# Audio tower on raw engine streams: expert-queue and result stages moved one step earlier on the vector engine, with a parameterised unroll and a shorter step schedule

A Trainium2 kernel in raw Bass, reviewed for correctness before it was run.

## The reference

~~~python
import numpy as np
import jax
import jax.numpy as jnp
def _softmax(x, axis=-1):
    return jax.nn.softmax(x, axis=axis)
def _gelu(x):
    return jax.nn.gelu(x, approximate=True)
def _silu(x):
    return jax.nn.silu(x)
def _sigmoid(x):
    return jax.nn.sigmoid(x)
def _layernorm(x, axis=-1, eps=1e-05):
    m = jnp.mean(x, axis=axis, keepdims=True)
    v = jnp.var(x, axis=axis, keepdims=True)
    return (x - m) / jnp.sqrt(v + eps)
def _scatter_add(tgt, idx, src, axis=0):
    return tgt.at[idx].add(src)
def _segment_sum(src, seg, n):
    return jax.ops.segment_sum(src, seg, n)
kernel_name = 'mk_audio_tower_d1_tok_aud1d1024_r4_9935ac'
def setup_inputs(seed: int=0):
    np.random.seed(seed)
    _w = jnp.asarray
    def _rec_inputs():
        import jax
        import jax.numpy as jnp
        _rk = jax.random.key(seed)
        x = -0.000392918 + 0.999932 * jax.random.normal(jax.random.fold_in(_rk, 1), (64, 4000), jnp.float32)
        return x
    x = _rec_inputs()
    def _L0_tok_setup():
        import jax, jax.numpy as jnp
        import numpy as np
        FRAME_SIZE = 256
        HOP_LENGTH = 64
        HIDDEN_DIM = 256
        BATCH = 32
        SIGNAL_LEN = 131072
        key = jax.random.key(seed)
        k1, k2 = jax.random.split(key)
        audio = jax.random.normal(k1, (BATCH, SIGNAL_LEN), dtype=jnp.float32)
        W = jax.random.normal(k2, (FRAME_SIZE, HIDDEN_DIM), dtype=jnp.float32) * 0.02
        b = jnp.zeros((HIDDEN_DIM,), dtype=jnp.float32)
        return {'audio': audio, 'W': W, 'b': b}
    _L0_tok_all = _L0_tok_setup()
    _L0_tok_in = {k: v for k, v in _L0_tok_all.items() if k in ('W', 'b')}
    del _L0_tok_all
    def _L0_attn_setup():
        import jax, jax.numpy as jnp
        import numpy as np
        from math import sqrt
        EMBED = 256
        HEADS = 16
        key = jax.random.key(seed)
        k1, k2, k3, k4, k5 = jax.random.split(key, 5)
        x = jax.random.normal(k1, (2, 512, EMBED), dtype=jnp.float32)
        s = 1.0 / sqrt(EMBED)
        W_qkv = jax.random.normal(k2, (EMBED, 3 * EMBED), dtype=jnp.float32) * s
        b_qkv = jax.random.normal(k3, (3 * EMBED,), dtype=jnp.float32) * 0.01
        W_out = jax.random.normal(k4, (EMBED, EMBED), dtype=jnp.float32) * s
        b_out = jax.random.normal(k5, (EMBED,), dtype=jnp.float32) * 0.01
        return {'x': x, 'W_qkv': W_qkv, 'b_qkv': b_qkv, 'W_out': W_out, 'b_out': b_out}
    _L0_attn_all = _L0_attn_setup()
    _L0_attn_in = {k: v for k, v in _L0_attn_all.items() if k in ('W_qkv', 'b_qkv', 'W_out', 'b_out')}
    del _L0_attn_all
    def _L0_ffn_setup():
        import jax, jax.numpy as jnp
        import numpy as np
        EXPERT_NUM = 8
        CAPACITY = 100
        key = jax.random.key(seed)
        k1, k2, k3 = jax.random.split(key, 3)
        B, S, H, E = (8, 512, 256, EXPERT_NUM)
        x = jax.random.normal(k1, (B, S, H), dtype=jnp.float32)
        w_gate = jax.random.normal(k2, (H, E), dtype=jnp.float32) * 0.02
        w_expert = jax.random.normal(k3, (H, H), dtype=jnp.float32) * 0.02
        b_expert = jnp.zeros((H,), dtype=jnp.float32)
        return {'x': x, 'w_gate': w_gate, 'w_expert': w_expert, 'b_expert': b_expert}
    _L0_ffn_all = _L0_ffn_setup()
    _L0_ffn_in = {k: v for k, v in _L0_ffn_all.items() if k in ('w_gate', 'w_expert', 'b_expert')}
    del _L0_ffn_all
    return {'x': x, 'L0_tok_W': _L0_tok_in['W'], 'L0_tok_b': _L0_tok_in['b'], 'L0_attn_W_qkv': _L0_attn_in['W_qkv'], 'L0_attn_b_qkv': _L0_attn_in['b_qkv'], 'L0_attn_W_out': _L0_attn_in['W_out'], 'L0_attn_b_out': _L0_attn_in['b_out'], 'L0_ffn_w_gate': _L0_ffn_in['w_gate'], 'L0_ffn_w_expert': _L0_ffn_in['w_expert'], 'L0_ffn_b_expert': _L0_ffn_in['b_expert']}
def reference(x, L0_tok_W, L0_tok_b, L0_attn_W_qkv, L0_attn_b_qkv, L0_attn_W_out, L0_attn_b_out, L0_ffn_w_gate, L0_ffn_w_expert, L0_ffn_b_expert):
    import jax
    import jax.numpy as jnp
    def _L0_tok_ref(audio, W, b):
        import jax, jax.numpy as jnp
        import numpy as np
        FRAME_SIZE = 256
        HOP_LENGTH = 64
        HIDDEN_DIM = 256
        BATCH = 32
        SIGNAL_LEN = 131072
        signal_length = audio.shape[1]
        num_frames = (signal_length - FRAME_SIZE) // HOP_LENGTH + 1
        indices = jnp.arange(FRAME_SIZE)[None, :] + jnp.arange(num_frames)[:, None] * HOP_LENGTH
        frames = audio[:, indices]
        window = jnp.hanning(FRAME_SIZE).astype(audio.dtype)
        frames = frames * window[None, None, :]
        out = jnp.einsum('bnf,fh->bnh', frames, W) + b
        return out
    def _L0_attn_ref(x, W_qkv, b_qkv, W_out, b_out):
        import jax, jax.numpy as jnp
        import numpy as np
        from math import sqrt
        EMBED = 256
        HEADS = 16
        B, N, E = x.shape
        H = HEADS
        d = E // H
        qkv = x @ W_qkv + b_qkv
        q, k, v = jnp.split(qkv, 3, axis=2)
        q = q.reshape(B, N, H, d)
        k = k.reshape(B, N, H, d)
        v = v.reshape(B, N, H, d)
        energy = jnp.einsum('bqhe,bkhe->bqhk', q, k)
        attn = jax.nn.softmax(energy, axis=-1) / sqrt(E)
        out = jnp.einsum('bihv,bvhd->bihd', attn, v)
        out = out.reshape(B, N, E)
        return out @ W_out + b_out
    def _L0_ffn_ref(x, w_gate, w_expert, b_expert):
        import jax, jax.numpy as jnp
        import numpy as np
        EXPERT_NUM = 8
        CAPACITY = 100
        B, S, H = x.shape
        E, C = (EXPERT_NUM, CAPACITY)
        hs = x.reshape(-1, H)
        logits = hs @ w_gate
        probs = jax.nn.softmax(logits, axis=1)
        best = jnp.argmax(probs, axis=1)
        mask = jax.nn.one_hot(best, E, dtype=jnp.int32)
        gate = jnp.sum(probs * mask.astype(probs.dtype), axis=1)
        locations = jnp.cumsum(mask, axis=0) - 1
        mask = mask * (locations < C).astype(jnp.int32)
        loc_sum = jnp.sum(locations * mask, axis=1)
        new_gates = gate[:, None] * mask.astype(probs.dtype)
        loc_oh = jax.nn.one_hot(loc_sum, C, dtype=probs.dtype)
        combine = new_gates[:, :, None] * loc_oh[:, None, :]
        dispatch = (combine != 0).astype(hs.dtype)
        dispatched = jnp.einsum('tec,th->ech', dispatch, hs).reshape(E * C, H)
        expert_out = dispatched @ w_expert + b_expert
        combined = combine.reshape(-1, E * C) @ expert_out
        return combined.reshape(B, S, H)
    h = _L0_tok_ref(x, L0_tok_W, L0_tok_b)
    h = h + _L0_attn_ref(_layernorm(h, axis=-1), L0_attn_W_qkv, L0_attn_b_qkv, L0_attn_W_out, L0_attn_b_out)
    h = h + _L0_ffn_ref(_layernorm(h, axis=-1), L0_ffn_w_gate, L0_ffn_w_expert, L0_ffn_b_expert)
    return h
_drawn_inputs = setup_inputs
def setup_inputs(seed=0):
    import zlib
    import numpy as np
    out = dict(_drawn_inputs(seed))
    spreads = {'L0_tok_b': (0.0, 0.1), 'L0_ffn_b_expert': (0.0, 0.1)}
    factors = {'L0_attn_b_qkv': 7.913}
    for name, (base, spread) in spreads.items():
        noise = np.random.default_rng([zlib.crc32(name.encode()), seed]).standard_normal(out[name].shape)
        drawn = base * np.exp(spread * noise) if base else spread * noise
        out[name] = jnp.asarray(drawn.astype(out[name].dtype))
    for name, factor in factors.items():
        out[name] = (out[name] * factor).astype(out[name].dtype)
    return out
~~~

## The kernel before

This version passed the check below.

~~~python
from contextlib import ExitStack
import concourse.bass as bass
from concourse import mybir
F32 = mybir.dt.float32
BF16 = mybir.dt.bfloat16
ALU = mybir.AluOpType
ACT = mybir.ActivationFunctionType
AX = mybir.AxisListType
BATCH, SAMPLES = 64, 4000
FRAME, HOP, HID = 256, 64, 256
HEADS, HD = 16, 16
EXPERTS, CAPACITY = 8, 100
TOK = (SAMPLES - FRAME) // HOP + 1
BLOCKS = TOK + 2
PAIRS = BATCH // 2
HALF = 64
P = 128
KC = HID // P
HG = HEADS // KC
HP = HEADS // 2
EPS = 1e-5
class Pair:
    def __init__(self, i, c):
        self.static = isinstance(i, int)
        self.i, self.c = i, c
        self.n = 2 * i + c
        self.par = c % 2
        self.half = i + c // 2
    def exists(self):
        return not self.static or 0 <= self.n < PAIRS
    def __add__(self, k):
        return Pair(self.i, self.c + k)
    def __sub__(self, k):
        return Pair(self.i, self.c - k)
LOOP_FROM, LOOP_TO = 6, PAIRS - 6
FIRST_STEP, LAST_STEP = -6, PAIRS + 2
def steps(eng, step):
    for t in range(FIRST_STEP, LOOP_FROM):
        step(Pair(0, t))
    with eng.Fori(0, (LOOP_TO - LOOP_FROM) // 2) as i:
        step(Pair(i, LOOP_FROM))
        step(Pair(i, LOOP_FROM + 1))
    for t in range(LOOP_TO, LAST_STEP + 1):
        step(Pair(0, t))
def after(eng, sem, pair, each=1):
    if pair.exists():
        eng.wait_ge(sem, (pair.n + 1) * each)
def after_latest(eng, *events):
    for sem, pair, each in events:
        if pair.exists():
            after(eng, sem, pair, each)
            return
def after_dma(eng, sems, pair, count):
    if pair.exists():
        eng.wait_ge(sems[pair.par], (pair.half + 1) * 16 * count)
def audio_tower(nc, x, tok_w, tok_b, w_qkv, b_qkv, w_out, b_out, w_gate, w_expert, b_expert,
                window, ident_in, order_in, out):
    with ExitStack() as ctx:
        def sb(name, shape, dt=F32):
            return ctx.enter_context(nc.sbuf_tensor(name, shape, dt))
        def ps(name, shape, dt=F32):
            return ctx.enter_context(nc.psum_tensor(name, shape, dt))
        def sem(name):
            return ctx.enter_context(nc.semaphore(name))
        ident = sb("ident", [P, P])
        order_f = sb("order_f", [P, 2 * P + EXPERTS])
        order = sb("order", [P, 2 * P], BF16)
        rank = order_f[:, 2 * P:2 * P + EXPERTS]
        win = sb("win", [P, KC])
        wtok = sb("wtok", [P, KC, HID])
        wqkv = sb("wqkv", [P, KC, 3 * HID])
        wout = sb("wout", [P, KC, HID])
        wffn = sb("wffn", [P, KC, HID + EXPERTS])
        tokb = sb("tokb", [P, HID])
        expb = sb("expb", [P, HID])
        outb = sb("outb", [P, HID])
        qkvb = sb("qkvb", [P, 3 * KC])
        qkb, vb = qkvb[:, 0:2 * KC], qkvb[:, 2 * KC:3 * KC]
        vb_wide = sb("vb_wide", [P, KC, P])
        sums_of = sb("sums_of", [P, 2 * HD])
        eps = sb("eps", [P, 1])
        half_exp = sb("half_exp", [P, 1])
        blk = [sb(f"blk{j}", [P, P]) for j in range(2)]
        blkT = [sb(f"blkT{j}", [P, P + 4]) for j in range(2)]
        h = [sb(f"h{j}", [P, HID]) for j in range(2)]
        xn = [sb(f"xn{j}", [P, HID]) for j in range(2)]
        xnT = [sb(f"xnT{j}", [P, KC, P]) for j in range(2)]
        qk = [sb(f"qk{j}", [P, 2 * KC, P]) for j in range(2)]
        kdiag = [sb(f"kdiag{j}", [P, KC * 2, HG, TOK]) for j in range(2)]
        vdiag = [sb(f"vdiag{j}", [P, 2, HP, 2 * HD]) for j in range(2)]
        top = [sb(f"top{j}", [P, HEADS]) for j in range(2)]
        shifted = [sb(f"shifted{j}", [P, HEADS, TOK]) for j in range(2)]
        prob = [sb(f"prob{j}", [P, HEADS, HALF]) for j in range(2)]
        probT = [sb(f"probT{j}", [P, HP, P]) for j in range(2)]
        rsum = [sb(f"rsum{j}", [P, KC, P]) for j in range(2)]
        attT = [sb(f"attT{j}", [P, KC, P]) for j in range(2)]
        h2 = [sb(f"h2_{j}", [P, HID]) for j in range(2)]
        xn2 = [sb(f"xn2_{j}", [P, HID]) for j in range(2)]
        xn2T = [sb(f"xn2T{j}", [P, KC, P]) for j in range(2)]
        y_raw = [sb(f"y_raw{j}", [P, HID + EXPERTS]) for j in range(2)]
        y = [sb(f"y{j}", [P, HID]) for j in range(2)]
        res = [sb(f"res{j}", [P, HID]) for j in range(2)]
        stat = [[sb(f"stat{l}_{j}", [P, 6]) for j in range(2)] for l in range(2)]
        mv = [[sb(f"mv{l}_{j}", [P, 2]) for j in range(2)] for l in range(2)]
        veps = [[sb(f"veps{l}_{j}", [P, 1]) for j in range(2)] for l in range(2)]
        rstd = [[sb(f"rstd{l}_{j}", [P, 1]) for j in range(2)] for l in range(2)]
        resid = sb("resid", [P, PAIRS * HID])
        gtop = [sb(f"gtop{j}", [P, 1]) for j in range(2)]
        glog = [sb(f"glog{j}", [P, EXPERTS]) for j in range(2)]
        gexp = [sb(f"gexp{j}", [P, EXPERTS]) for j in range(2)]
        gsum = [sb(f"gsum{j}", [P, 1]) for j in range(2)]
        gate = [sb(f"gate{j}", [P, 1]) for j in range(2)]
        ghit = [sb(f"ghit{j}", [P, EXPERTS]) for j in range(2)]
        gbest = [sb(f"gbest{j}", [P, 1]) for j in range(2)]
        mask = [sb(f"mask{j}", [P, EXPERTS], BF16) for j in range(2)]
        place = [sb(f"place{j}", [P, EXPERTS]) for j in range(2)]
        keep8 = [sb(f"keep8_{j}", [P, EXPERTS]) for j in range(2)]
        kept = [sb(f"kept{j}", [P, 1]) for j in range(2)]
        weight = [sb(f"weight{j}", [P, 1]) for j in range(2)]
        carry = sb("carry", [P, EXPERTS])
        ps_s = ps("ps_s", [P, KC, 512])
        ps_pT = ps("ps_pT", [P, HP, P])
        ps_qk = ps("ps_qk", [P, 2 * KC, P])
        ps_t = ps("ps_t", [P, 512])
        ps_p = ps("ps_p", [P, 512])
        ps_o = ps("ps_o", [P, 2, KC, P])
        s_w_tok = sem("s_w_tok")
        s_w_qkv = sem("s_w_qkv")
        s_w_out = sem("s_w_out")
        s_w_ffn = sem("s_w_ffn")
        s_blocks = [sem(f"s_blocks{j}") for j in range(2)]
        s_kdiag = [sem(f"s_kdiag{j}") for j in range(2)]
        s_stored = [sem(f"s_stored{j}") for j in range(2)]
        s_zeroed = sem("s_zeroed")
        s_wtok = sem("s_wtok")
        s_order = sem("s_order")
        s_vb_wide = sem("s_vb_wide")
        s_vb_mm = sem("s_vb_mm")
        s_outb = sem("s_outb")
        blkT_done = sem("blkT_done")
        tok_done = sem("tok_done")
        xnT_done = sem("xnT_done")
        qk_done = sem("qk_done")
        v_done = sem("v_done")
        score_done = sem("score_done")
        pT_done = sem("pT_done")
        pv_done = sem("pv_done")
        out_done = sem("out_done")
        xn2T_done = sem("xn2T_done")
        ffn_done = sem("ffn_done")
        count_done = sem("count_done")
        blkT_ready = sem("blkT_ready")
        xnT_ready = sem("xnT_ready")
        v_ready = sem("v_ready")
        prob_ready = sem("prob_ready")
        pT_ready = sem("pT_ready")
        xn2T_ready = sem("xn2T_ready")
        gsum_ready = sem("gsum_ready")
        qk_ready = sem("qk_ready")
        y_raw_ready = sem("y_raw_ready")
        h_ready = sem("h_ready")
        stat_ready = [sem(f"stat_ready{l}") for l in range(2)]
        mv_ready = [sem(f"mv_ready{l}") for l in range(2)]
        xn_ready = sem("xn_ready")
        top_ready = sem("top_ready")
        shifted_ready = sem("shifted_ready")
        rsum_ready = sem("rsum_ready")
        att_ready = sem("att_ready")
        h2_ready = sem("h2_ready")
        xn2_ready = sem("xn2_ready")
        gtop_ready = sem("gtop_ready")
        glog_ready = sem("glog_ready")
        ghit_ready = sem("ghit_ready")
        gbest_ready = sem("gbest_ready")
        mask_ready = sem("mask_ready")
        gate_ready = sem("gate_ready")
        place_ready = sem("place_ready")
        kept_ready = sem("kept_ready")
        weight_ready = sem("weight_ready")
        carry_ready = sem("carry_ready")
        res_ready = sem("res_ready")
        veps_ready = [sem(f"veps_ready{l}") for l in range(2)]
        rstd_ready = [sem(f"rstd_ready{l}") for l in range(2)]
        resid_ready = sem("resid_ready")
        y_ready = sem("y_ready")
        block = ctx.enter_context(nc.Block())
        def row(v):
            return bass.AP(tensor=v.tensor, offset=v.offset, ap=[[0, P], [1, v.shape[0]]])
        @block.sync
        def _(sp):
            loads = [
                (s_w_tok, wtok[:], tok_w.rearrange("(c p) n -> p c n", p=P)),
                (s_w_tok, ident[:], ident_in),
                (s_w_tok, win[:], window),
                (s_w_tok, tokb[:], row(tok_b)),
                (s_w_qkv, wqkv[:], w_qkv.rearrange("(c p) n -> p c n", p=P)),
                (s_w_qkv, qkvb[:], b_qkv),
                (s_w_out, wout[:], w_out.rearrange("(c p) n -> p c n", p=P)),
                (s_w_out, outb[:], row(b_out)),
                (s_w_ffn, wffn[:, :, 0:HID], w_expert.rearrange("(c p) n -> p c n", p=P)),
                (s_w_ffn, wffn[:, :, HID:], w_gate.rearrange("(c p) n -> p c n", p=P)),
                (s_w_ffn, expb[:], row(b_expert)),
                (s_w_ffn, order_f[:], order_in),
            ]
            def load_blocks(u):
                after(sp, blkT_done, u - 2)
                for b in range(2):
                    src = x[0:1, 0:P]
                    src = bass.AP(tensor=src.tensor, offset=(2 * u.n + b) * SAMPLES, ap=[[HOP, BLOCKS], [1, P]])
                    sp.dma_start(blk[u.par][HALF * b:HALF * b + BLOCKS, :], src).then_inc(s_blocks[u.par], 16)
            def spread_k(u):
                after(sp, qk_ready, u, 2 * KC)
                after(sp, score_done, u - 2, KC)
                for hh in range(HG):
                    rows = slice(HD * hh, HD * hh + HD)
                    src = qk[u.par][rows, KC:2 * KC, :].rearrange("p c (b n) -> p (c b) n", b=2)[:, :, 0:TOK]
                    sp.dma_start(kdiag[u.par][rows, :, hh, :], src).then_inc(s_kdiag[u.par], 16)
            def store(u):
                after(sp, res_ready, u)
                for b in range(2):
                    dst = bass.AP(tensor=out.tensor, offset=(2 * u.n + b) * TOK * HID, ap=[[HID, TOK], [1, HID]])
                    sp.dma_start(dst, res[u.par][HALF * b:HALF * b + TOK, :]).then_inc(s_stored[u.par], 16)
            sp.wait_ge(s_zeroed, 1)
            first = True
            def step(t):
                nonlocal first
                if (t - 3).exists():
                    store(t - 3)
                if (t + 2).exists():
                    if t.static and t.n == -2:
                        sp.wait_ge(s_zeroed, 2)
                    spread_k(t + 2)
                if (t + 6).exists():
                    load_blocks(t + 6)
                if first:
                    for landed, dst, src in loads:
                        sp.dma_start(dst, src).then_inc(landed, 16)
                    first = False
            steps(sp, step)
            for j in range(2):
                sp.wait_ge(s_stored[j], PAIRS // 2 * 2 * 16)
        @block.gpsimd
        def _(pool):
            for t_ in blk:
                last = nc.gpsimd.memset(t_[:], 0.0)
            last.then_inc(s_zeroed, 1)
            for t_ in kdiag:
                last = nc.gpsimd.memset(t_[:], 0.0)
            last.then_inc(s_zeroed, 1)
            nc.gpsimd.memset(eps[:], EPS)
            nc.gpsimd.memset(half_exp[:], -0.5)
            for t_ in blkT + vdiag + prob + [carry, sums_of]:
                last = nc.gpsimd.memset(t_[:], 0.0)
            last.then_inc(s_zeroed, 1)
            pool.wait_ge(s_zeroed, 3)
            def inverse_deviation(l, u):
                after(pool, mv_ready[l], u)
                nc.gpsimd.tensor_tensor(veps[l][u.par][:], mv[l][u.par][:, 1:2], eps[:], ALU.add).then_inc(veps_ready[l], 1)
                after(pool, veps_ready[l], u)
                nc.gpsimd.tensor_tensor(rstd[l][u.par][:], veps[l][u.par][:], half_exp[:], ALU.pow).then_inc(rstd_ready[l], 1)
            def attention_residual(u):
                if u.static and u.n == 0:
                    pool.wait_ge(s_outb, 1)
                after(pool, h_ready, u)
                nc.gpsimd.tensor_tensor(resid[:, bass.ds(u.n * HID, HID)], h[u.par][:], outb[:], ALU.add).then_inc(resid_ready, 1)
            def expert_bias(u):
                after(pool, y_raw_ready, u)
                after(pool, res_ready, u - 2)
                nc.gpsimd.tensor_tensor(y[u.par][:], y_raw[u.par][:, 0:HID], expb[:], ALU.add).then_inc(y_ready, 1)
            def step(t):
                if (t - 2).exists():
                    expert_bias(t - 2)
                if (t - 1).exists():
                    inverse_deviation(1, t - 1)
                if (t + 3).exists():
                    inverse_deviation(0, t + 3)
                    attention_residual(t + 3)
            steps(pool, step)
        @block.scalar
        def _(act):
            act.wait_ge(s_zeroed, 3)
            def transposed_xn2(u):
                after(act, xn2T_done, u)
                after(act, ffn_done, u - 2)
                nc.scalar.copy(xn2T[u.par][:], ps_t[:, 0:HID]).then_inc(xn2T_ready, 1)
            def exponentials(u):
                after(act, shifted_ready, u, KC)
                after(act, pT_done, u - 2, KC)
                nc.scalar.activation(prob[u.par][:, :, 0:TOK], shifted[u.par][:], ACT.Exp).then_inc(prob_ready, 1)
            def values(u):
                after(act, v_done, u)
                after(act, pv_done, u - 2)
                for r in range(2):
                    rows = slice(HALF * r, HALF * r + HALF)
                    nc.scalar.copy(vdiag[u.par][rows, :, :, HD * r:HD * r + HD],
                                   ps_t[rows, 0:HID].rearrange("k (b p d) -> k b p d", b=2, d=HD)).then_inc(v_ready, 1)
            def queries_keys(u):
                after(act, qk_done, u)
                after(act, score_done, u - 2, KC)
                after_dma(act, s_kdiag, u - 2, HG)
                for m in range(2 * KC):
                    nc.scalar.activation(qk[u.par][:, m, :], ps_qk[:, m, :], ACT.Identity, bias=qkb[:, m:m + 1]).then_inc(qk_ready, 1)
            def expert(u):
                after(act, ffn_done, u)
                after(act, y_ready, u - 2)
                after(act, glog_ready, u - 2)
                nc.scalar.copy(y_raw[u.par][:], ps_p[:, 0:HID + EXPERTS]).then_inc(y_raw_ready, 1)
            def gate_sum(u):
                after(act, glog_ready, u)
                nc.scalar.activation(gexp[u.par][:], glog[u.par][:], ACT.Exp, accum_out=gsum[u.par][:]).then_inc(gsum_ready, 1)
            def transposed_blocks(u):
                after(act, blkT_done, u)
                after(act, tok_done, u - 2)
                nc.scalar.copy(blkT[u.par][:, 0:P], ps_t[:, 0:P]).then_inc(blkT_ready, 1)
            def transposed_probs(u):
                after(act, pv_done, u - 2)
                for g in range(KC):
                    if u.exists():
                        act.wait_ge(pT_done, u.n * KC + g + 1)
                    part = slice(g * HP // KC, (g + 1) * HP // KC)
                    nc.scalar.copy(probT[u.par][:, part, :], ps_pT[:, part, :]).then_inc(pT_ready, 1)
            def transposed_xn(u):
                after(act, xnT_done, u)
                after(act, v_done, u - 2)
                nc.scalar.copy(xnT[u.par][:], ps_t[:, 0:HID]).then_inc(xnT_ready, 1)
            def step(t):
                if (t + 2).exists():
                    transposed_xn(t + 2)
                if (t - 2).exists():
                    expert(t - 2)
                if t.exists():
                    exponentials(t)
                if (t + 2).exists():
                    queries_keys(t + 2)
                if (t + 1).exists():
                    values(t + 1)
                if (t - 2).exists():
                    gate_sum(t - 2)
                if t.exists():
                    transposed_probs(t)
                if (t + 4).exists():
                    transposed_blocks(t + 4)
                if (t - 1).exists():
                    transposed_xn2(t - 1)
            steps(act, step)
        @block.vector
        def _(dve):
            def window_weights():
                dve.wait_ge(s_w_tok, 4 * 16)
                for c in range(KC):
                    nc.vector.tensor_scalar(wtok[:, c, :], wtok[:, c, :], win[:, c:c + 1], None, ALU.mult).then_inc(s_wtok, 1)
            def value_bias():
                dve.wait_ge(s_w_qkv, 2 * 16)
                dve.wait_ge(s_zeroed, 3)
                for c in range(KC):
                    nc.vector.tensor_scalar(vb_wide[:, c, :], vb[:, c:c + 1].to_broadcast([P, P]), 1.0 / HID ** 0.5, None, ALU.mult).then_inc(s_vb_wide, 1)
                for r in range(2):
                    last = nc.vector.memset(sums_of[HALF * r:HALF * r + TOK, HD * r:HD * r + HD], HID ** 0.5)
                last.then_inc(s_vb_wide, 1)
            def output_bias():
                dve.wait_ge(s_w_out, 2 * 16)
                dve.wait_ge(s_vb_mm, 1)
                nc.vector.tensor_tensor(outb[:], ps_p[:, 0:HID], outb[:], ALU.add).then_inc(s_outb, 1)
            def token_order():
                dve.wait_ge(s_w_ffn, 4 * 16)
                nc.vector.tensor_copy(order[:], order_f[:, 0:2 * P]).then_inc(s_order, 1)
            def aggregate(l, u):
                nc.vector.bn_aggr(mv[l][u.par][:], stat[l][u.par][:]).then_inc(mv_ready[l], 1)
            def residual(u):
                after(dve, res_ready, u - 2)
                after(dve, out_done, u)
                after(dve, resid_ready, u)
                nc.vector.tensor_tensor(h2[u.par][:], ps_p[:, 0:HID], resid[:, bass.ds(u.n * HID, HID)], ALU.add).then_inc(h2_ready, 1)
                after(dve, h2_ready, u)
                nc.vector.bn_stats(stat[1][u.par][:], h2[u.par][:]).then_inc(stat_ready[1], 1)
            def normalize2(u):
                after(dve, rstd_ready[1], u)
                after(dve, xn2T_done, u - 2)
                nc.vector.tensor_scalar(xn2[u.par][:], h2[u.par][:], mv[1][u.par][:, 0:1], rstd[1][u.par][:], ALU.subtract, ALU.mult).then_inc(xn2_ready, 1)
            def gate_value(u):
                after(dve, gsum_ready, u)
                nc.vector.reciprocal(gate[u.par][:], gsum[u.par][:]).then_inc(gate_ready, 1)
            def queue_places(u):
                j = u.par
                after(dve, count_done, u)
                after(dve, carry_ready, u - 1)
                nc.vector.tensor_tensor(place[j][:], ps_qk[:, 0, 0:EXPERTS], carry[:], ALU.add).then_inc(place_ready, 1)
                nc.vector.tensor_tensor(carry[:], ps_qk[:, 0, EXPERTS:2 * EXPERTS], carry[:], ALU.add).then_inc(carry_ready, 1)
            def gate_weight(u):
                j = u.par
                after(dve, place_ready, u)
                nc.vector.scalar_tensor_tensor(keep8[j][:], place[j][:], float(CAPACITY), mask[j][:], ALU.is_le, ALU.mult,
                                               accum_out=kept[j][:]).then_inc(kept_ready, 1)
                after(dve, kept_ready, u)
                after(dve, gate_ready, u)
                nc.vector.tensor_tensor(weight[j][:], kept[j][:], gate[j][:], ALU.mult).then_inc(weight_ready, 1)
            def result(u):
                after(dve, weight_ready, u)
                after(dve, y_ready, u)
                after_dma(dve, s_stored, u - 2, 2)
                nc.vector.scalar_tensor_tensor(res[u.par][:], y[u.par][:], weight[u.par][:], h2[u.par][:], ALU.mult, ALU.add).then_inc(res_ready, 1)
            def maximum(u, g):
                dve.wait_ge(score_done, u.n * KC + g + 1)
                nc.vector.tensor_reduce(top[u.par][:, g * HG:(g + 1) * HG],
                                        ps_s[:, g, 0:HG * TOK].rearrange("q (h k) -> q h k", h=HG), AX.X, ALU.max).then_inc(top_ready, 1)
            def shift(u, g):
                dve.wait_ge(top_ready, u.n * KC + g + 1)
                part = slice(g * HG, (g + 1) * HG)
                nc.vector.tensor_tensor(shifted[u.par][:, part, :], ps_s[:, g, 0:HG * TOK].rearrange("q (h k) -> q h k", h=HG),
                                        top[u.par][:, part].unsqueeze(2).to_broadcast([P, HG, TOK]), ALU.subtract).then_inc(shifted_ready, 1)
            def logits(u):
                j = u.par
                after(dve, y_raw_ready, u)
                nc.vector.tensor_reduce(gtop[j][:], y_raw[j][:, HID:], AX.X, ALU.max).then_inc(gtop_ready, 1)
                after(dve, gtop_ready, u)
                nc.vector.tensor_scalar(glog[j][:], y_raw[j][:, HID:], gtop[j][:], None, ALU.subtract).then_inc(glog_ready, 1)
            def best_expert(u):
                j = u.par
                after(dve, glog_ready, u)
                nc.vector.scalar_tensor_tensor(ghit[j][:], glog[j][:], 0.0, rank, ALU.is_ge, ALU.mult).then_inc(ghit_ready, 1)
                after(dve, ghit_ready, u)
                nc.vector.tensor_reduce(gbest[j][:], ghit[j][:], AX.X, ALU.max).then_inc(gbest_ready, 1)
                after(dve, gbest_ready, u)
                nc.vector.tensor_scalar(mask[j][:], rank, gbest[j][:], None, ALU.is_equal).then_inc(mask_ready, 1)
            def tokens(u):
                after(dve, tok_done, u)
                after(dve, resid_ready, u - 2)
                nc.vector.tensor_tensor(h[u.par][:], ps_p[:, 0:HID], tokb[:], ALU.add).then_inc(h_ready, 1)
                after(dve, h_ready, u)
                nc.vector.bn_stats(stat[0][u.par][:], h[u.par][:]).then_inc(stat_ready[0], 1)
            def normalize(u):
                after(dve, rstd_ready[0], u)
                after(dve, xnT_done, u - 2)
                nc.vector.tensor_scalar(xn[u.par][:], h[u.par][:], mv[0][u.par][:, 0:1], rstd[0][u.par][:], ALU.subtract, ALU.mult).then_inc(xn_ready, 1)
            def inverse_sums(u):
                after(dve, pv_done, u)
                nc.vector.reciprocal(rsum[u.par][:], ps_o[:, 1, :, :]).then_inc(rsum_ready, 1)
            def attention_out(u):
                after(dve, rsum_ready, u)
                after(dve, out_done, u - 2)
                nc.vector.tensor_tensor(attT[u.par][:], ps_o[:, 0, :, :], rsum[u.par][:], ALU.mult).then_inc(att_ready, 1)
            def step(t):
                if t.static and t.n == -2:
                    value_bias()
                if t.static and t.n == -1:
                    output_bias()
                    token_order()
                if (t + 2).exists():
                    normalize(t + 2)
                if (t - 1).exists():
                    inverse_sums(t - 1)
                    attention_out(t - 1)
                if (t - 3).exists():
                    queue_places(t - 3)
                if t.exists():
                    maximum(t, 0)
                    after(dve, prob_ready, t - 2)
                    shift(t, 0)
                    maximum(t, 1)
                    shift(t, 1)
                if (t - 2).exists():
                    logits(t - 2)
                if (t - 3).exists():
                    gate_weight(t - 3)
                    result(t - 3)
                if (t - 1).exists():
                    residual(t - 1)
                    after(dve, stat_ready[1], t - 1)
                if (t - 2).exists():
                    best_expert(t - 2)
                if (t - 1).exists():
                    aggregate(1, t - 1)
                if (t + 3).exists():
                    tokens(t + 3)
                if (t - 1).exists():
                    normalize2(t - 1)
                if (t + 3).exists():
                    after(dve, stat_ready[0], t + 3)
                if (t - 2).exists():
                    gate_value(t - 2)
                if (t + 3).exists():
                    aggregate(0, t + 3)
            window_weights()
            steps(dve, step)
        @block.tensor
        def _(pe):
            pe.wait_ge(s_w_tok, 4 * 16)
            pe.wait_ge(s_wtok, KC)
            def output_bias():
                pe.wait_ge(s_w_out, 2 * 16)
                pe.wait_ge(s_vb_wide, KC + 1)
                pe.wait_ge(h_ready, 2)
                for c in range(KC):
                    last = nc.tensor.matmul(ps_p[:, 0:HID], vb_wide[:, c, :], wout[:, c, :], start=(c == 0), stop=(c == KC - 1))
                last.then_inc(s_vb_mm, 1)
                pe.wait_ge(s_outb, 1)
                pe.wait_ge(s_order, 1)
            def transpose_blocks(u):
                after_dma(pe, s_blocks, u, 2)
                after_latest(pe, (v_ready, u - 3, 2), (xnT_ready, u - 2, 1), (blkT_ready, u - 1, 1))
                nc.tensor.transpose(ps_t[:, 0:P], blk[u.par][:], ident[:]).then_inc(blkT_done, 1)
            def tokens(u):
                after(pe, blkT_ready, u)
                after_latest(pe, (h2_ready, u - 4, 1), (h_ready, u - 1, 1))
                for c in range(KC):
                    last = nc.tensor.matmul(ps_p[:, 0:HID], blkT[u.par][:, 2 * c:2 * c + P], wtok[:, c, :], start=(c == 0), stop=(c == KC - 1))
                last.then_inc(tok_done, 1)
            def transpose_xn(u):
                after(pe, xn_ready, u)
                after_latest(pe, (xn2T_ready, u - 4, 1), (blkT_ready, u + 1, 1))
                for c in range(KC):
                    last = nc.tensor.transpose(ps_t[:, P * c:P * c + P], xn[u.par][:, P * c:P * c + P], ident[:])
                last.then_inc(xnT_done, 1)
            def queries_keys(u):
                after(pe, xnT_ready, u)
                after_latest(pe, (carry_ready, u - 5, 1), (qk_ready, u - 1, 2 * KC))
                for m in range(2 * KC):
                    for c in range(KC):
                        last = nc.tensor.matmul(ps_qk[:, m, :], wqkv[:, c, P * m:P * m + P], xnT[u.par][:, c, :], start=(c == 0), stop=(c == KC - 1))
                last.then_inc(qk_done, 1)
            def values(u):
                after_latest(pe, (xnT_ready, u + 1, 1), (xn2T_ready, u - 3, 1))
                for b in range(2):
                    for c in range(KC):
                        for r in range(2):
                            w = wqkv[:, c, 2 * HID:3 * HID].rearrange("f (p r d) -> f r p d", r=2, d=HD)[:, r]
                            last = nc.tensor.matmul(ps_t[HALF * r:HALF * r + HALF, P * b:P * b + P],
                                                    xnT[u.par][:, c, HALF * b:HALF * b + HALF], w,
                                                    start=(c == 0), stop=(c == KC - 1))
                last.then_inc(v_done, 1)
            def scores(u):
                after_dma(pe, s_kdiag, u, HG)
                after(pe, qk_ready, u, 2 * KC)
                after(pe, shifted_ready, u - 1, KC)
                for g in range(KC):
                    for b in range(2):
                        last = nc.tensor.matmul(ps_s[HALF * b:HALF * b + HALF, g, 0:HG * TOK],
                                                qk[u.par][:, g, HALF * b:HALF * b + HALF],
                                                kdiag[u.par][:, 2 * g + b, :, :].rearrange("p h k -> p (h k)"), start=True, stop=True)
                    last.then_inc(score_done, 1)
            def transpose_probs(u):
                after(pe, prob_ready, u)
                after(pe, pT_ready, u - 1, KC)
                for p in range(HP):
                    last = nc.tensor.transpose(ps_pT[:, p, :], prob[u.par][:, 2 * p:2 * p + 2, :].rearrange("q h k -> q (h k)"), ident[:])
                    if p % (HP // KC) == HP // KC - 1:
                        last.then_inc(pT_done, 1)
            def weighted_values(u):
                after(pe, v_ready, u, 2)
                after(pe, att_ready, u - 1)
                quads = HP // KC
                for g in range(KC):
                    pe.wait_ge(pT_ready, u.n * KC + g + 1)
                    for b in range(2):
                        for c in range(quads):
                            p = g * quads + c
                            nc.tensor.matmul(ps_o[2 * HD * c:2 * HD * (c + 1), 0, g, HALF * b:HALF * b + HALF],
                                             vdiag[u.par][:, b, p, :], probT[u.par][:, p, HALF * b:HALF * b + HALF], start=True, stop=True)
                for c in range(quads):
                    last = nc.tensor.matmul(ps_o[2 * HD * c:2 * HD * (c + 1), 1, :, :], sums_of[:], probT[u.par][:, c::quads, :], start=True, stop=True)
                last.then_inc(pv_done, 1)
            def project(u):
                after(pe, att_ready, u)
                after_latest(pe, (y_raw_ready, u - 1, 1), (h_ready, u + 3, 1))
                for c in range(KC):
                    last = nc.tensor.matmul(ps_p[:, 0:HID], attT[u.par][:, c, :], wout[:, c, :], start=(c == 0), stop=(c == KC - 1))
                last.then_inc(out_done, 1)
            def transpose_xn2(u):
                after(pe, xn2_ready, u)
                after_latest(pe, (blkT_ready, u + 5, 1), (v_ready, u + 2, 2), (xn2T_ready, u - 1, 1))
                for c in range(KC):
                    last = nc.tensor.transpose(ps_t[:, P * c:P * c + P], xn2[u.par][:, P * c:P * c + P], ident[:])
                last.then_inc(xn2T_done, 1)
            def expert(u):
                after(pe, xn2T_ready, u)
                after_latest(pe, (h_ready, u + 4, 1), (h2_ready, u, 1))
                for c in range(KC):
                    last = nc.tensor.matmul(ps_p[:, 0:HID + EXPERTS], xn2T[u.par][:, c, :], wffn[:, c, :], start=(c == 0), stop=(c == KC - 1))
                last.then_inc(ffn_done, 1)
            def counts(u):
                after(pe, mask_ready, u)
                after_latest(pe, (qk_ready, u + 4, 2 * KC), (carry_ready, u - 1, 1))
                for c in range(2):
                    last = nc.tensor.matmul(ps_qk[:, 0, EXPERTS * c:EXPERTS * (c + 1)], order[:, P * c:P * c + P], mask[u.par][:], start=True, stop=True)
                last.then_inc(count_done, 1)
            def step(t):
                if t.static and t.n == -2:
                    pe.wait_ge(s_w_qkv, 2 * 16)
                if t.static and t.n == -1:
                    output_bias()
                if t.exists():
                    scores(t)
                if (t + 2).exists():
                    transpose_xn(t + 2)
                if (t - 2).exists():
                    expert(t - 2)
                if (t + 2).exists():
                    queries_keys(t + 2)
                if (t - 1).exists():
                    project(t - 1)
                if (t + 1).exists():
                    values(t + 1)
                if t.exists():
                    transpose_probs(t)
                if (t + 3).exists():
                    tokens(t + 3)
                if (t - 2).exists():
                    counts(t - 2)
                if (t + 4).exists():
                    transpose_blocks(t + 4)
                if t.exists():
                    weighted_values(t)
                if (t - 1).exists():
                    transpose_xn2(t - 1)
            steps(pe, step)
_INS = ["x", "L0_tok_W", "L0_tok_b", "L0_attn_W_qkv", "L0_attn_b_qkv", "L0_attn_W_out", "L0_attn_b_out",
        "L0_ffn_w_gate", "L0_ffn_w_expert", "L0_ffn_b_expert"]
def kernel(**inputs):
    import numpy as np
    import concourse.bacc as bacc
    from concourse.bass_utils import run_bass_kernel_spmd
    window = np.hanning(FRAME).astype(np.float32).reshape(KC, P).T
    ident = np.eye(P, dtype=np.float32)
    real = (np.arange(P) % HALF < TOK)[:, None]
    upto = np.arange(P)[:, None] <= np.arange(P)[None, :]
    rank = np.broadcast_to(EXPERTS - np.arange(EXPERTS), (P, EXPERTS))
    order = np.concatenate([upto & real, np.broadcast_to(real, (P, P)), rank], 1).astype(np.float32)
    inputs = dict(inputs, L0_attn_b_qkv=np.asarray(inputs["L0_attn_b_qkv"]).reshape(3 * KC, P).T)
    nc = bacc.Bacc("TRN2", target_bir_lowering=False, num_devices=1)
    arrays, args = {}, []
    consts = {"window": window, "ident": ident, "order": order}
    for name in _INS + list(consts):
        a = np.ascontiguousarray(consts[name] if name in consts else inputs[name])
        arrays[f"in_{name}"] = a
        args.append(nc.dram_tensor(f"in_{name}", a.shape, mybir.dt.from_np(a.dtype), kind="ExternalInput").ap())
    out = nc.dram_tensor("out", (BATCH, TOK, HID), F32, kind="ExternalOutput").ap()
    audio_tower(nc, *args, out)
    r = run_bass_kernel_spmd(nc, [arrays], core_ids=[0])
    return r.results[0]["out"]
~~~

## The change

The kernel runs framing, attention and a capacity-limited expert layer as a software pipeline over 32 pairs of batch items, with one instruction stream per engine and hand-placed semaphores. This version finishes a pair one step sooner. The queue places, gate weight and final result of pair `t - 2` run at the end of the vector engine's step `t`, the store follows in the same step, and the schedule ends one step earlier. The loop's unroll factor becomes a named constant, so that it can be varied without editing `Pair` and `steps` by hand.

~~~diff
--- before.py
+++ after.py
@@ -22,25 +22,26 @@
 class Pair:
     def __init__(self, i, c):
         self.static = isinstance(i, int)
         self.i, self.c = i, c
-        self.n = 2 * i + c
+        self.n = UNROLL * i + c
         self.par = c % 2
-        self.half = i + c // 2
+        self.half = UNROLL // 2 * i + c // 2
     def exists(self):
         return not self.static or 0 <= self.n < PAIRS
     def __add__(self, k):
         return Pair(self.i, self.c + k)
     def __sub__(self, k):
         return Pair(self.i, self.c - k)
+UNROLL = 2
 LOOP_FROM, LOOP_TO = 6, PAIRS - 6
-FIRST_STEP, LAST_STEP = -6, PAIRS + 2
+FIRST_STEP, LAST_STEP = -6, PAIRS + 1
 def steps(eng, step):
     for t in range(FIRST_STEP, LOOP_FROM):
         step(Pair(0, t))
-    with eng.Fori(0, (LOOP_TO - LOOP_FROM) // 2) as i:
-        step(Pair(i, LOOP_FROM))
-        step(Pair(i, LOOP_FROM + 1))
+    with eng.Fori(0, (LOOP_TO - LOOP_FROM) // UNROLL) as i:
+        for k in range(UNROLL):
+            step(Pair(i, LOOP_FROM + k))
     for t in range(LOOP_TO, LAST_STEP + 1):
         step(Pair(0, t))
 def after(eng, sem, pair, each=1):
     if pair.exists():
@@ -223,10 +224,10 @@
             sp.wait_ge(s_zeroed, 1)
             first = True
             def step(t):
                 nonlocal first
-                if (t - 3).exists():
-                    store(t - 3)
+                if (t - 2).exists():
+                    store(t - 2)
                 if (t + 2).exists():
                     if t.static and t.n == -2:
                         sp.wait_ge(s_zeroed, 2)
                     spread_k(t + 2)
@@ -449,21 +450,16 @@
                     normalize(t + 2)
                 if (t - 1).exists():
                     inverse_sums(t - 1)
                     attention_out(t - 1)
-                if (t - 3).exists():
-                    queue_places(t - 3)
                 if t.exists():
                     maximum(t, 0)
                     after(dve, prob_ready, t - 2)
                     shift(t, 0)
                     maximum(t, 1)
                     shift(t, 1)
                 if (t - 2).exists():
                     logits(t - 2)
-                if (t - 3).exists():
-                    gate_weight(t - 3)
-                    result(t - 3)
                 if (t - 1).exists():
                     residual(t - 1)
                     after(dve, stat_ready[1], t - 1)
                 if (t - 2).exists():
@@ -479,9 +475,12 @@
                 if (t - 2).exists():
                     gate_value(t - 2)
                 if (t + 3).exists():
                     aggregate(0, t + 3)
-            window_weights()
+                if (t - 2).exists():
+                    queue_places(t - 2)
+                    gate_weight(t - 2)
+                    result(t - 2)
             steps(dve, step)
         @block.tensor
         def _(pe):
             pe.wait_ge(s_w_tok, 4 * 16)
~~~

## The check

The check is the build for the chip, then a run in the instruction-level simulator with its race detector on. The run must end, and the outputs must be finite and agree with the reference within bounds. The ways it can end:

A. it passes
B. a data race: two accesses to the same memory (SBUF, PSUM or DRAM) that nothing orders, a PSUM bank conflict among them
C. a semaphore race: a wait that different increments can meet, or an increment or clear that is not ordered with a wait and can change what the wait sees
D. deadlock or hang: instructions wait on each other for ever, whether the build finds the cycle, the simulator stops, or the run times out
E. NaN or inf turns up in an output or on the way
F. wrong values: finite, but they differ from the reference by more than the check allows
G. a read of memory that was never written or still holds another tile's data, or an access out of bounds
H. the build refuses the kernel: no space, an operand or instruction that the hardware rules do not allow, or a check of the builder such as low-precision accumulation
I. the chip stops the program with an error

## The review, before the run

**Pair arithmetic.** `UNROLL` is 2, so `UNROLL * i + c` and `UNROLL // 2 * i + c // 2` equal the old expressions. `UNROLL` is bound before any `Pair` is built. The loop runs (26 − 6) // 2 = 10 trips of two steps, as before. Safe.

**Schedule end.** `LAST_STEP` is now `PAIRS + 1` = 33. The deepest stage is `t - 2`, which reaches pair 31 at t = 33. `store(t - 2)` also reaches pair 31, so each `s_stored[j]` gets 16 × 2 × 16 = 512, the value the tail waits for. Safe.

**Moved stages.** At the end of step t, `queue_places(t - 2)` waits on `count_done`. PE issues `counts(t - 2)` in its step t, after `tokens(t + 3)`. That needs `h2_ready(t - 1)` and `mask_ready(t - 2)`, both raised earlier in the same vector step. `result(t - 2)` needs `y_ready(t - 2)`, which Pool gives at the start of its step t. `gate_ready` comes from `gate_value(t - 2)` just above. No cycle.

**Sync queue.** `store(t - 2)` now stands ahead of `spread_k(t + 2)`. The scores that need that spread are in PE step t + 2, so the end of vector step t does not depend on it. No cycle.

**ps_qk.** `queries_keys(u)` waits on `carry_ready` of u − 5. In step t that is pair t − 3, finished at the end of vector step t − 1. The next queries therefore cannot overwrite counts that are still being read. Safe.

**Double buffers.** `h2` of parity t − 2 is rewritten by `residual(t)` in step t + 1, behind `after(dve, res_ready, u - 2)`. `res` is guarded by `s_stored` of u − 2, and `y` by `res_ready` of u − 2. `mask` and `place` are consumed before their parity returns. Safe.

**Start of the vector stream: least trust.** The last lines of the vector block were `window_weights()` and then `steps(dve, step)`. The diff removes `window_weights()` where it adds the three moved calls, and no line calls it elsewhere. The function is still defined, but it is now dead code.

It did two things. It multiplied `wtok` by the Hanning window, and each of its KC = 2 instructions carried `.then_inc(s_wtok, 1)`. Those are the only increments of `s_wtok` in the kernel.

The tensor block still opens with `pe.wait_ge(s_w_tok, 4 * 16)` and `pe.wait_ge(s_wtok, KC)`. The first is met by four DMAs. The second asks for 2 from a semaphore that stays at 0. PE never issues an instruction.

The rest follows:
- ACT stops in step −4, in `transposed_blocks(0)`, on `blkT_done` ≥ 1.
- The vector engine stops in step −3, in `tokens(0)`, on `tok_done` ≥ 1.
- Sync loads block pairs 0 and 1 and the weights, then stops in `load_blocks(2)` on `blkT_done` ≥ 1.
- Pool finishes its memsets, then stops in `inverse_deviation(0, 0)` on `mv_ready[0]`.

Every engine waits on a chain that ends at PE, and PE waits on an increment that no instruction makes.

**Could something fail earlier?** Only memsets and loads run before the stall. `blk` is zeroed before its loads, behind `sp.wait_ge(s_zeroed, 1)`, unchanged from the passing version. There is no new operand form for the build to refuse, and no PSUM access takes place. Wrong values from an unwindowed `wtok` would appear only if the PE wait had been removed too, and it was not.

Chances: A 2%, B 1%, C 1%, D 93%, E 0%, F 2%, G 0%, H 1%, I 0%.
Forecast: D.

## The result

The version deadlocked.

~~~text
DeadlockException: Deadlock detected!
simulate(): machine quiescent with 17 timeline(s) still parked — deadlock:
  core 0 I-1129: parked on SemWait { wait: SyncWait { sync_type: semaphore, id: 117, ant_name: Some("tok_done"), wait_mode: sem_ge_imm, wait_value: Some(1), wait_reg: None }, receive_overhead_ns: 7 }
  core 0 I-1131: parked on DeviceAcquire { device: Engine { engine: DVE, component: WAIT_STAGE }, role: OTHER, parts: DeviceParts { mask: 65535, mode: 0 } }
  core 0 I-1133: parked on DeviceAcquire { device: Engine { engine: DVE, component: WAIT_STAGE }, role: OTHER, parts: DeviceParts { mask: 65535, mode: 0 } }
  core 0 I-1135: parked on DeviceAcquire { device: Engine { engine: DVE, component: WAIT_STAGE }, role: OTHER, parts: DeviceParts { mask: 65535, mode: 0 } }
  core 0 I-2023: parked on SemWait { wait: SyncWait { sync_type: semaphore, id: 111, ant_name: Some("s_wtok"), wait_mode: sem_ge_imm, wait_value: Some(2), wait_reg: None }, receive_overhead_ns: 12 }
  core 0 I-399: parked on SemWait { wait: SyncWait { sync_type: semaphore, id: 140, ant_name: Some("mv_ready0"), wait_mode: sem_ge_imm, wait_value: Some(1), wait_reg: None }, receive_overhead_ns: 35 }
  core 0 I-401: parked on DeviceAcquire { device: Engine { engine: Pool, component: WAIT_STAGE }, role: OTHER, parts: DeviceParts { mask: 65535, mode: 0 } }
  core 0 I-403: parked on DeviceAcquire { device: Engine { engine: Pool, component: WAIT_STAGE }, role: OTHER, parts: DeviceParts { mask: 65535, mode: 0 } }
  core 0 I-620: parked on SemWait { wait: SyncWait { sync_type: semaphore, id: 116, ant_name: Some("blkT_done"), wait_mode: sem_ge_imm, wait_value: Some(1), wait_reg: None }, receive_overhead_ns: 8 }
  core 0 I-622: parked on DeviceAcquire { device: Engine { engine: Activation, component: WAIT_STAGE }, role: OTHER, parts: DeviceParts { mask: 65535, mode: 0 } }
  core 0 I-624: parked on DeviceAcquire { device: Engine { engine: Activation, component: WAIT_STAGE }, role: OTHER, parts: DeviceParts { mask: 65535, mode: 0 } }
  core 0 I-626: parked on DeviceAcquire { device: Engine { engine: Activation, component: WAIT_STAGE }, role: OTHER, parts: DeviceParts { mask: 65535, mode: 0 } }
  core 0 I-627: parked on DeviceAcquire { device: Engine { engine: Activation, component: WAIT_STAGE }, role: OTHER, parts: DeviceParts { mask: 65535, mode: 0 } }
  core 0 I-628: parked on DeviceAcquire { device: Engine { engine: Activation, component: WAIT_STAGE }, role: OTHER, parts: DeviceParts { mask: 65535, mode: 0 } }
[cut]
~~~

## The repair

A later version passed the same check. Against the failing version:

~~~diff
--- before.py
+++ after.py
@@ -480,6 +480,7 @@
                     queue_places(t - 2)
                     gate_weight(t - 2)
                     result(t - 2)
+            window_weights()
             steps(dve, step)
         @block.tensor
         def _(pe):
~~~

## Why

**The fault.** The diff ends the vector engine's `step` with three moved calls. In the same hunk it deletes `window_weights()`, which stood just before `steps(dve, step)`. The function is still defined, but nothing calls it. Its loop over `KC` holds the only increments of `s_wtok` in the kernel: `.then_inc(s_wtok, 1)`, once per chunk. `KC` is `HID // P` = 256 // 128 = 2, so the semaphore should reach 2. With no call it stays at 0.

**Waiter and missing holder, in code order.** The tensor block begins with `pe.wait_ge(s_w_tok, 4 * 16)` and then `pe.wait_ge(s_wtok, KC)`, both before `steps(pe, step)`. In the passing version the two increments came first in the vector stream, ahead of its `steps` call. Here no stream contains them. This is not a cycle: PE waits for an increment that no instruction makes, and the other engines wait behind PE.

**How the message comes about.**
- The four DMAs on `s_w_tok` land and PE passes its first wait. It then parks on `s_wtok` with `wait_value: Some(2)`, the entry I-2023.
- PE never issues `transpose_blocks(0)`, so `blkT_done` stays 0. ACT first reaches that semaphore in step −4, in `transposed_blocks(0)`. The printed entry waits on `blkT_done` for 1, and parked Activation instructions follow it.
- PE never issues `tokens(0)`, so `tok_done` stays 0. The vector engine waits for 1 in step −3, in its own `tokens(0)`. Parked DVE instructions follow that entry.
- The vector engine therefore never aggregates statistics. Pool waits on `mv_ready0` for 1 in `inverse_deviation(0, 0)`, also in step −3.
- By the code, Sync should stop in `load_blocks(2)` on `blkT_done`. The list is cut after 14 of its 17 entries, and none of those printed is clearly Sync's.

The entries on `WAIT_STAGE` name no semaphore. They stand beside a semaphore wait of the same engine and read as instructions queued behind it.

**The repair.** It adds one line, `window_weights()`, before `steps(dve, step)`. That restores the two increments and also the work they announce, the multiplication of `wtok` by the Hanning window that the reference applies to each frame. It is therefore a cure. Deleting PE's wait instead would have removed this stall but left `wtok` unwindowed, so the tokens would come out finite and wrong (not run).

The line's position matters as well. The vector stream runs in order and stalls on `tok_done` inside `steps`, so a call placed after `steps` would leave the same stall (not run).

**What had no part in it.** `UNROLL`, the rewritten `Pair` and loop, `LAST_STEP = PAIRS + 1`, `store(t - 2)` and the move of `queue_places`, `gate_weight` and `result` to `t - 2` all remain in the repaired version, which passed.

**Not settled.** The failing run stopped before any pair was computed, so by itself it says nothing about the moved stages. Only the repaired run speaks for them. No run shows what the new schedule does to speed.

## On a chip

Yes: the code leaves PE waiting for 2 on a semaphore that no instruction raises, so the kernel would hang on a chip and end in an execution timeout. The Trainium skill's page "Debugging Trainium Hangs" lists unsatisfiable semaphore waits among the causes of kernel hangs; no chip run is shown.

## The review in hindsight

The review was right in both cause and letter. The deciding step was to read the deleted lines of the vector hunk as well as the added ones: "The diff removes `window_weights()` where it adds the three moved calls, and no line calls it elsewhere." It then went from the dead function to its side effect, "Those are the only increments of `s_wtok` in the kernel", and matched that against `pe.wait_ge(s_wtok, KC)`.

It also settled the choice of letter. Unwindowed weights would by themselves be wrong values, but the unchanged PE wait comes before any matmul, so the stall comes first.

The stops it predicted for PE, ACT, the vector engine and Pool agree with the printed semaphores and values. The stop it gave for Sync follows from the code but cannot be identified in the printed part of the message. Its finding that the moved stages are safe is borne out by the repaired version, which keeps them all and passed. No real flaw shows.

## What to carry to other kernels

When calls are moved about in hand-synchronised code, read the deleted lines as carefully as the added ones, one-off setup calls beside the loop above all. For every deleted call, list the semaphores it raised and look for a remaining increment for each wait on them; a function that is still defined but no longer called is easy to overlook. When such a wait hangs, restore the producer rather than drop the wait, because the producer may also do work that the result needs.
